# A change to a kernel

A Trainium2 kernel in Tile for eight cores. Each change is traced through the code before it is run; then its result is given, and at the end why.

## The inputs

From the reference program:

~~~python
kernel_name = 'mk_xattn_seq_d1_seqx_r4_64a91f'
~~~

The reference program's inputs, by name, type and shape, before any split over the cores:

~~~text
x: bfloat16 [16, 112, 320]
ctx_2048: bfloat16 [16, 375, 512]
fside_S_0: bfloat16 [112]
L0_xattn_W_q: bfloat16 [320, 320]
L0_xattn_W_k: bfloat16 [512, 320]
L0_xattn_W_v: bfloat16 [512, 320]
L0_xattn_W_k_ip: bfloat16 [512, 320]
L0_xattn_W_v_ip: bfloat16 [512, 320]
L0_xattn_W_out: bfloat16 [320, 320]
L0_xattn_b_out: bfloat16 [320]
~~~

## The kernel

This version passes the check below.

~~~python
from contextlib import ExitStack
from concourse import mybir
from concourse.bass import ds
from concourse.bass_primitives import MemoryType
from concourse.libnrt import (
    PhysicalAddress,
    get_dma_mask_from_physical,
    logical_to_physical_core_id,
)
F32 = mybir.dt.float32
BF = mybir.dt.bfloat16
ACT = mybir.ActivationFunctionType
ALU = mybir.AluOpType
AX = mybir.AxisListType
ET = mybir.EngineType
S, C, E, H, DH, T, NIP = 112, 320, 512, 20, 16, 371, 4
TB = 124
NT = (124, 124, 123)
VW_ = 21
CH = 4
CW = CH * S
CS = (128, 128, 64)
LSC = 2.0 ** 20
ZLO, ZHI = 2.0 ** -12, 2.0 ** 24
HC = C // 2
GROUPS = [list(range(8))]
def input_shard_spec():
    b8 = ("core_a", "core_b", "hbm")
    return {"x": (b8, None, None), "ctx_2048": (b8, None, None)}
def kernel(tc, ins, outs):
    nc = tc.nc
    x, ctx, fside = ins["x"], ins["ctx_2048"], ins["fside_S_0"]
    W = {k: ins["L0_xattn_" + k] for k in ("W_q", "W_k", "W_v", "W_k_ip", "W_v_ip", "W_out", "b_out")}
    out = outs[0]
    PE, V, A, G, SP = nc.tensor, nc.vector, nc.scalar, nc.gpsimd, nc.sync
    with ExitStack() as st:
        sb = st.enter_context(tc.sbuf_pool(name="sb", bufs=1))
        ps_s = st.enter_context(tc.psum_pool(name="ps_s", bufs=2))
        ps_y = st.enter_context(tc.psum_pool(name="ps_y", bufs=4))
        def t(shape, dt, name):
            return sb.tile(shape, dt, name=name)
        def bank(kind, shape, dt=F32):
            return {"s": ps_s, "y": ps_y}[kind].tile(shape, dt, name=kind)
        cx = [t([TB, 3, E], BF, f"cx{b}") for b in range(2)]
        ip_sb = t([8, E], BF, "ip_sb")
        wk = t([128, 4, C], BF, "wk")
        wv = t([128, 4, C + 8], BF, "wv")
        wki = t([128, 4, C], BF, "wki")
        wvi = t([128, 4, C], BF, "wvi")
        wq = t([128, 3, C], BF, "wq")
        wo = t([128, 3, C], BF, "wo")
        x_sb = t([S, 2, C], BF, "x_sb")
        fs_b = t([S, 1], BF, "fs_b")
        fs = t([S, 1], F32, "fs")
        wz = t([128, 512], BF, "wz")
        ident = t([128, 128], BF, "ident")
        m8 = t([128, 8], F32, "m8")
        m2 = t([128, 2], F32, "m2")
        sel = t([128, CH, CH], BF, "sel")
        NPT, NPR = 4, 3
        PT = [t([TB, 3, CW + 16], BF, f"PT{i}") for i in range(NPT)]
        PR = [t([TB, 3, CW + 16], BF, f"PR{i}") for i in range(NPR)]
        kT = [t([128, 3, 3 * TB + 4], BF, f"kT{b}") for b in range(2)]
        qb = [t([128, 3, 2, S], BF, f"qb{b}") for b in range(2)]
        va = [t([TB, 3, H, VW_], BF, f"va{b}") for b in range(2)]
        gat = [t([S, 7, C], BF, f"gat{b}") for b in range(2)]
        cT = [t([128, 4, 3 * TB], BF, f"cT{b}") for b in range(2)]
        U = [[t([TB, 3 * TB], BF, f"U{b}{i}") for i in range(3)] for b in range(2)]
        xT = t([128, 3, 2 * S], BF, "xT")
        qT = t([128, 3, 2 * S], BF, "qT")
        ipn = t([8, E], BF, "ipn")
        sq = t([8, E], F32, "sq")
        n2 = t([8, 1], F32, "n2")
        ipT = t([128, 4, 8], BF, "ipT")
        bdk = t([128, 3, 2, 8, 4], BF, "bdk")
        bdv = t([128, 3, 2, 8, 4], BF, "bdv")
        RW = CH * VW_ + CH
        rs = t([S, 10, RW], F32, "rs")
        w = [t([S, H], F32, f"w{b}") for b in range(2)]
        ez = [t([S, H], F32, f"ez{b}") for b in range(2)]
        rz = [t([S, H], F32, f"rz{b}") for b in range(2)]
        at = [t([S, H, DH], BF, f"at{b}") for b in range(2)]
        aT = [t([128, 3, S], BF, f"aT{b}") for b in range(2)]
        aip = t([S, 2, 80], F32, "aip")
        VWt = [t([97, C], BF, f"VW{b}") for b in range(2)]
        pbT = [t([97, S], BF, f"pbT{b}") for b in range(2)]
        zc = t([S, 10, CH], F32, "zc")
        zi = t([S, 10, CH], BF, "zi")
        zn = t([1, 10 * CH], F32, "zn")
        zs = t([1, 1], F32, "zs")
        ones = t([S, 1], BF, "ones")
        mr = t([S, CH], F32, "mr")
        pf = t([S, CH, T], BF, "pf")
        pts = t([TB, CH, 3, S], BF, "pts")
        kst = t([DH, CH, T + 1], BF, "kst")
        qst = t([DH, CH, S], BF, "qst")
        cxs = t([TB, 2, 3, E], BF, "cxs")
        vas = t([TB, 2, 3, H, VW_], BF, "vas")
        sqs = t([S, E], BF, "sqs")
        nst = t([S, CH], F32, "nst")
        pbx = t([80, S], BF, "pbx")
        nq = t([S, 10, CH], F32, "nq")
        dr = st.enter_context(tc.tile_pool(name="dr", bufs=1, space=MemoryType.DRAM))
        kd = dr.tile([2 * C, T + 1], BF, name="kd")
        qd = dr.tile([2 * C, S], BF, name="qd")
        osb = [t([S, C], BF, f"osb{b}") for b in range(2)]
        oview = out.rearrange("(r b) s c -> b s r c", b=2)
        def w512(w):
            return w[:, :].rearrange("(k p) c -> p k c", p=128)
        R = {}
        held = {}
        def setup():
            cv = [ctx[b, 0:372, :].rearrange("(p j) e -> p j e", j=3) for b in range(2)]
            A.preload_act_table_set("natural_log_exp_and_others")
            SP.dma_start(out=cx[0][:, 0, :], in_=cv[0][:, 0, :])
            SP.dma_start(out=cx[0][:, 1:3, :], in_=cv[0][:, 1:3, :])
            SP.dma_start(out=x_sb[:, 0, :], in_=x[0, :, :])
            SP.dma_start(out=wq[:, 0:2, :], in_=W["W_q"][0:256, :].rearrange("(k p) c -> p k c", p=128))
            SP.dma_start(out=wq[0:64, 2, :], in_=W["W_q"][256:320, :])
            for b in range(2):
                SP.dma_start(out=ip_sb[4 * b:4 * b + 4, :], in_=ctx[b, 371:375, :])
            SP.dma_start(out=wk[:], in_=w512(W["W_k"]))
            SP.dma_start(out=x_sb[:, 1, :], in_=x[1, :, :])
            SP.dma_start(out=wv[:, :, 0:C], in_=w512(W["W_v"]))
            SP.dma_start(out=cx[1][:], in_=cv[1])
            SP.dma_start(out=wki[:], in_=w512(W["W_k_ip"]))
            SP.dma_start(out=wvi[:], in_=w512(W["W_v_ip"]))
            SP.dma_start(out=wo[:, 0:2, :], in_=W["W_out"][0:256, :].rearrange("(k p) c -> p k c", p=128))
            SP.dma_start(out=wo[0:64, 2, :], in_=W["W_out"][256:320, :])
            V.memset(wz[:], 0.0)
            pz = bank("y", [128, 512])
            for _ in range(4):
                PE.matmul(pz[:], lhsT=wz[:, 0:128], rhs=wz[:], start=True, stop=True)
            G.memset(wq[64:128, 2, :].bitcast(F32), 0.0)
            G.memset(xT[64:128, 2, :].bitcast(F32), 0.0)
            G.memset(ident[:], 1.0)
            G.affine_select(out=ident[:], in_=ident[:], pattern=[[-1, 128]], compare_op=ALU.is_equal,
                            fill=0.0, base=0, channel_multiplier=1)
            G.memset(m8[:], DH ** -0.5)
            G.affine_select(out=m8[:], in_=m8[:], pattern=[[-16, 8]], compare_op=ALU.is_ge,
                            fill=0.0, base=0, channel_multiplier=1)
            G.affine_select(out=m8[:], in_=m8[:], pattern=[[16, 8]], compare_op=ALU.is_ge,
                            fill=0.0, base=15, channel_multiplier=-1)
            V.tensor_reduce(out=m2[:], in_=m8[:].rearrange("p (k s) -> p s k", s=2), axis=AX.X, op=ALU.add)
            G.dma_start(out=fs_b[:], in_=fside[:].unsqueeze(1))
            for b in range(2):
                G.memset(VWt[b][64:96, :].bitcast(F32), 0.0)
                G.memset(pbT[b][64:96, :].bitcast(F32), 0.0)
                G.memset(pbT[b][96:97, :], 1.0)
                G.dma_start(out=VWt[b][96:97, :], in_=W["b_out"][:].unsqueeze(0))
            for p_ in PT + PR:
                G.memset(p_[:, :, CW:CW + 16], 0.0)
            for b in range(2):
                G.memset(va[b][:, :, :, 16:17], 1.0)
                G.memset(kT[b][:, :, 3 * TB:], 0.0)
            G.memset(ones[:], 1.0)
            G.memset(sel[:], 0.0)
            G.memset(sel[:].rearrange("p a b -> p (a b)")[:, 0:CH * CH:CH + 1], 1.0)
            held["cc"] = st.enter_context(tc.collective(replica_groups=GROUPS, shared_outs=[g[:] for g in gat], sems=3))
            G.tensor_copy(out=fs[:], in_=fs_b[:])
        def ctr_half(b, pc, half, js=(0, 1, 2)):
            for j in js:
                for k in (2 * half, 2 * half + 1):
                    PE.transpose(pc[half][:, k % 2, j * TB:(j + 1) * TB], cx[b][:, j, 128 * k:128 * (k + 1)], ident[0:TB, 0:TB])
        def cev(b, pc, half, eng):
            (V.tensor_copy if eng is V else A.copy)(out=cT[b][:, 2 * half:2 * half + 2, :], in_=pc[half][:])
        def xtrans(b, kind="y"):
            bs = slice(b * S, (b + 1) * S)
            px = bank(kind, [128, 3, S], BF)
            for k in range(3):
                PE.transpose(px[0:CS[k], k, :], x_sb[:, b, 128 * k:128 * k + CS[k]], ident[0:S, 0:S])
            V.tensor_copy(out=xT[:, 0:2, bs], in_=px[:, 0:2, :])
            V.tensor_copy(out=xT[0:64, 2, bs], in_=px[0:64, 2, :])
        def qproj(b, kind="y"):
            bs = slice(b * S, (b + 1) * S)
            pq = bank(kind, [128, 3, S])
            for i in range(3):
                for k in range(3):
                    PE.matmul(pq[0:CS[i], i, :], lhsT=wq[:, k, 128 * i:128 * i + CS[i]], rhs=xT[:, k, bs],
                              start=k == 0, stop=k == 2)
            A.copy(out=qT[:, 0:2, bs], in_=pq[:, 0:2, :])
            A.copy(out=qT[0:64, 2, bs], in_=pq[0:64, 2, :])
        def qblk(b, eng, i0, i1):
            bs = slice(b * S, (b + 1) * S)
            n, m = CS[i0], i1 - i0
            eng.tensor_tensor(out=qb[b][0:n, i0:i1], in0=qT[0:n, i0:i1, bs].unsqueeze(2).broadcast_to([n, m, 2, S]),
                              in1=m2[0:n, :].unsqueeze(1).unsqueeze(3).broadcast_to([n, m, 2, S]), op=ALU.mult)
        def kproj(b, i, kind="y"):
            pk = bank(kind, [128, 420])[:, 0:3 * TB]
            for k in range(4):
                PE.matmul(pk[0:CS[i]], lhsT=wk[:, k, 128 * i:128 * i + CS[i]], rhs=cT[b][:, k, :], start=k == 0, stop=k == 3)
            A.copy(out=kT[b][0:CS[i], i, 0:3 * TB], in_=pk[0:CS[i]])
        def gram(b, i, kind="y"):
            pg = held["pg", b, i] = bank(kind, [TB, 3 * TB])
            for k in range(4):
                PE.matmul(pg[:, i * TB:], lhsT=cT[b][:, k, i * TB:(i + 1) * TB], rhs=cT[b][:, k, i * TB:], start=k == 0, stop=k == 3)
        def gevac(b, i):
            pg = held["pg", b, i]
            V.tensor_copy(out=U[b][i][:, i * TB:(i + 1) * TB], in_=pg[:, i * TB:(i + 1) * TB])
            if i < 2:
                A.mul(out=U[b][i][:, (i + 1) * TB:], in_=pg[:, (i + 1) * TB:], mul=2.0)
        def gram_(b, i):
            gram(b, i)
            gevac(b, i)
        def vproj(b, j, kind="y"):
            pv = bank(kind, [TB, C + 8])
            for k in range(4):
                PE.matmul(pv[:], lhsT=cT[b][:, k, j * TB:(j + 1) * TB], rhs=wv[:, k, :], start=k == 0, stop=k == 3)
            A.copy(out=va[b][:, j, :, 0:16], in_=pv[:, 0:C].rearrange("p (h d) -> p h d", d=16))
            V.tensor_copy(out=va[b][:, j, :, 17:21], in_=pv[:, C + 4 * b:C + 4 * b + 4].unsqueeze(1).broadcast_to([TB, H, 4]))
        def ip_sq():
            A.activation(out=sq[:], in_=ip_sb[:], func=ACT.Square, accum_out=n2[:])
        def ip_ln():
            V.tensor_scalar(out=n2[:], in0=n2[:], scalar1=1e-24, scalar2=None, op0=ALU.max)
            A.activation(out=n2[:], in_=n2[:], func=ACT.Ln, scale=LSC)
            A.activation(out=n2[:], in_=n2[:], func=ACT.Exp, scale=-0.5)
        def ip_nrm():
            V.tensor_scalar(out=ipn[:], in0=ip_sb[:], scalar1=n2[:], scalar2=0.5 * LSC, op0=ALU.mult, op1=ALU.mult)
        def ip_trans(kind="y"):
            pt = bank(kind, [128, 8, 8], BF)
            for k in range(4):
                PE.transpose(pt[:, k, :], ip_sb[:, 128 * k:128 * (k + 1)], ident[0:8, 0:8])
                PE.transpose(pt[:, 4 + k, :], ipn[:, 128 * k:128 * (k + 1)], ident[0:8, 0:8])
            V.tensor_copy(out=wv[:, :, C:C + 8], in_=pt[:, 4:8, :])
            V.tensor_copy(out=ipT[:], in_=pt[:, 0:4, :])
        def ip_kv(wt, bd, kind="y"):
            pk = bank(kind, [128, 3, 2, 4])
            for i in range(3):
                for k in range(4):
                    PE.matmul(pk[0:CS[i], i], lhsT=wt[:, k, 128 * i:128 * i + CS[i]], rhs=ipT[:, k, :], start=k == 0, stop=k == 3)
            for i in range(3):
                n, nh = CS[i], CS[i] // 16
                V.tensor_tensor(out=bd[0:n, i, :, 0:nh, :], in0=pk[0:n, i].unsqueeze(2).broadcast_to([n, 2, nh, 4]),
                                in1=m8[0:n, 0:nh].unsqueeze(1).unsqueeze(3).broadcast_to([n, 2, nh, 4]), op=ALU.mult)
        def ip_score(b, kind="y"):
            pa = bank(kind, [S, 80])
            for i in range(3):
                n, nh = CS[i], CS[i] // 16
                PE.matmul(pa[:, 32 * i:32 * i + 4 * nh], lhsT=qT[0:n, i, b * S:(b + 1) * S], rhs=bdk[0:n, i, b, 0:nh, :], start=True, stop=True)
            V.tensor_copy(out=aip[:, b, :], in_=pa[:])
        def ip_vw(b, late=False, kind="y"):
            pw = bank(kind, [80, C])
            for i in range(3):
                n, nh = CS[i], CS[i] // 16
                PE.matmul(pw[32 * i:32 * i + 4 * nh, :], lhsT=bdv[0:n, i, b, 0:nh, :], rhs=wo[0:n, i, :], start=True, stop=True)
            held["pw", b] = pw
            if not late:
                ip_vw_out(b)
        def ip_vw_out(b):
            A.mul(out=VWt[b][0:80, :], in_=held["pw", b][:], mul=DH ** 0.5)
        seq = [(b, c) for b in range(2) for c in range(5)]
        def score(ns, js):
            tiles = {n: bank("s", [128, 2, 512]) for n in ns}
            for j in js:
                o = (j - js[0]) * 2 * S
                for n in ns:
                    b, c = seq[n]
                    for p in range(2):
                        r = 64 * (c % 2) + 32 * p
                        PE.matmul(tiles[n][:, p, o:o + 2 * S], lhsT=kT[b][r:r + 32, c // 2, j * TB:j * TB + 128],
                                  rhs=qb[b][r:r + 32, c // 2, :, :], start=True, stop=True)
            for n in ns:
                for j in js:
                    o = (j - js[0]) * 2 * S
                    A.activation(out=PT[n % NPT][0:NT[j], j, 0:CW].rearrange("p (a f) -> p a f", a=2),
                                 in_=tiles[n][0:NT[j], :, o:o + 2 * S], func=ACT.Exp)
        def ymul(n, j, kind="y"):
            b, c = seq[n]
            P_, Q_ = PT[n % NPT], PR[n % NPR]
            y_ = bank(kind, [128, 512])
            for i2 in range(j + 1):
                PE.matmul(y_[0:NT[j], 0:CW], lhsT=U[b][i2][0:NT[i2], j * TB:j * TB + NT[j]],
                          rhs=P_[0:NT[i2], i2, 0:CW], start=i2 == 0, stop=i2 == j)
            V.tensor_tensor(out=Q_[0:NT[j], j, 0:CW], in0=y_[0:NT[j], 0:CW], in1=P_[0:NT[j], j, 0:CW], op=ALU.mult)
        def pv(r, n):
            b, c = seq[n]
            for hh in range(CH):
                for j in range(3):
                    PE.matmul(r[:, hh * VW_:(hh + 1) * VW_], lhsT=PT[n % NPT][0:NT[j], j, hh * S:hh * S + 128],
                              rhs=va[b][0:NT[j], j, CH * c + hh, :], start=j == 0, stop=j == 2)
        def pv_nsq(n, kind="y"):
            b, c = seq[n]
            r = bank(kind, [128, RW])
            pv(r, n)
            if 0 < n < 9:
                nsq(r[:, CH * VW_:], n - 1, (0,))
            m = RW if 0 < n < 9 else CH * VW_
            A.copy(out=rs[:, n, 0:m], in_=r[0:S, 0:m])
        def presum(n):
            Q_ = PR[n % NPR]
            G.tensor_tensor(out=Q_[:, 0, 0:CW], in0=Q_[:, 0, 0:CW], in1=Q_[:, 1, 0:CW], op=ALU.add)
            G.tensor_tensor(out=Q_[0:NT[2], 0, 0:CW], in0=Q_[0:NT[2], 0, 0:CW], in1=Q_[0:NT[2], 2, 0:CW], op=ALU.add)
        def nsq(q, n, js, first=True, last=True):
            for j in js:
                for hh in range(CH):
                    PE.matmul(q, lhsT=PR[n % NPR][0:NT[j], j, hh * S:hh * S + 128], rhs=sel[0:NT[j], hh, :],
                              start=first and j == js[0] and hh == 0, stop=last and j == js[-1] and hh == CH - 1)
        tl = [dict(fu=t([S, H, 4], F32, f"fu{b}"), mx=t([S, H], F32, f"mx{b}"), sm=t([S, H], F32, f"sm{b}"),
                   pb=t([S, H, 4], BF, f"pb{b}")) for b in range(2)]
        def rv(b, c0, c1):
            return rs[:, 5 * b + c0:5 * b + c1, 0:CH * VW_].rearrange("p c (h w) -> p c h w", w=VW_)
        def hv(x_, c0, c1):
            return x_[:, CH * c0:CH * c1].rearrange("p (c h) -> p c h", h=CH)
        def tail_ez(b, c0, c1):
            z = rv(b, c0, c1)[:, :, :, 16]
            V.scalar_tensor_tensor(out=hv(ez[b], c0, c1), in0=z, scalar=1e-24, in1=z, op0=ALU.mult, op1=ALU.mult)
        def tail_rz(b, c0, c1):
            V.reciprocal(out=hv(rz[b], c0, c1), in_=rv(b, c0, c1)[:, :, :, 16])
        def tail_a(b, c0, c1, eng):
            eng.tensor_tensor(out=at[b][:, CH * c0:CH * c1, :].rearrange("p (c h) d -> p c h d", h=CH), in0=rv(b, c0, c1)[:, :, :, 0:16],
                              in1=hv(rz[b], c0, c1).unsqueeze(3).broadcast_to([S, c1 - c0, CH, DH]), op=ALU.mult)
        def tail_w(b, c0, c1, src=None):
            if src is None:
                src = rs[:, 5 * b + c0 + 1:5 * b + c1 + 1, CH * VW_:]
            V.tensor_tensor(out=hv(w[b], c0, c1), in0=src, in1=hv(ez[b], c0, c1), op=ALU.max)
        def tail_ln(b):
            A.activation(out=w[b][:], in_=w[b][:], func=ACT.Ln, scale=LSC)
            A.activation(out=w[b][:], in_=w[b][:], func=ACT.Exp, scale=-0.5)
        def tail_at(b, i0, i1, kind="y"):
            pa = bank(kind, [128, 3, S], BF)
            for i in range(i0, i1):
                PE.transpose(pa[0:CS[i], i, :], at[b][:, 8 * i:8 * i + CS[i] // 16, :], ident[0:S, 0:S])
            if i0 == 0:
                A.copy(out=aT[b][:, 0:2, :], in_=pa[:, 0:2, :])
            if i1 == 3:
                A.copy(out=aT[b][0:64, 2, :], in_=pa[0:64, 2, :])
        def tail_c1(b):
            d = tl[b]
            fu = d["fu"]
            V.tensor_tensor(out=fu[:].rearrange("p (c h) n -> p c h n", h=CH), in0=rv(b, 0, 5)[:, :, :, 17:21],
                            in1=hv(w[b], 0, 5).unsqueeze(3).broadcast_to([S, 5, CH, 4]), op=ALU.mult)
        def tail_c2(b):
            fu = tl[b]["fu"]
            V.tensor_tensor(out=fu[:], in0=fu[:], in1=aip[:, b, :].rearrange("p (h n) -> p h n", n=4), op=ALU.add)
        def tail_c3(b):
            d = tl[b]
            mx = d["mx"]
            V.tensor_reduce(out=mx[:], in_=d["fu"][:], axis=AX.X, op=ALU.max)
        def tail_c4(b):
            d = tl[b]
            fu = d["fu"]
            V.tensor_tensor(out=fu[:], in0=fu[:], in1=d["mx"][:].unsqueeze(2).broadcast_to([S, H, 4]), op=ALU.subtract)
        def tail_ex(b):
            fu = tl[b]["fu"]
            A.activation(out=fu[:], in_=fu[:], func=ACT.Exp)
        def tail_d1(b):
            d = tl[b]
            sm = d["sm"]
            V.tensor_reduce(out=sm[:], in_=d["fu"][:], axis=AX.X, op=ALU.add)
        def tail_d2(b):
            sm = tl[b]["sm"]
            V.reciprocal(out=sm[:], in_=sm[:])
        def tail_d3g(b):
            d = tl[b]
            G.tensor_scalar(out=d["sm"][:], in0=d["sm"][:], scalar1=fs[:], scalar2=None, op0=ALU.mult)
            G.tensor_tensor(out=d["pb"][:], in0=d["fu"][:], in1=d["sm"][:].unsqueeze(2).broadcast_to([S, H, 4]), op=ALU.mult)
        def tail_d3(b):
            d = tl[b]
            pb = d["pb"]
            V.scalar_tensor_tensor(out=pb[:], in0=d["fu"][:], scalar=fs[:], in1=d["sm"][:].unsqueeze(2).broadcast_to([S, H, 4]),
                                   op0=ALU.mult, op1=ALU.mult)
        def tail_pt(b, kind="y", via=None):
            d = tl[b]
            pp = bank(kind, [80, S], BF)
            PE.transpose(pp[:], d["pb"][:], ident[0:S, 0:S])
            if via is not None:
                V.tensor_copy(out=via[:], in_=pp[:])
                G.tensor_copy(out=pbT[b][0:80, :], in_=via[:])
                return
            (V.tensor_copy if b else A.copy)(out=pbT[b][0:80, :], in_=pp[:])
        def tail_o(b, kind="y"):
            tl[b]["po"] = [bank(kind, [S, HC]) for _ in range(2)]
            tail_ox(b)
        def tail_ox(b):
            po = tl[b]["po"]
            for v in range(2):
                PE.matmul(po[v][:], lhsT=ident[0:S, 0:S], rhs=x_sb[:, b, HC * v:HC * v + HC], start=True, stop=False)
        def tail_oa(b, i0, i1):
            for i in range(i0, i1):
                for v in range(2):
                    PE.matmul(tl[b]["po"][v][:], lhsT=aT[b][0:CS[i], i, :], rhs=wo[0:CS[i], i, HC * v:HC * v + HC],
                              start=False, stop=False)
        def tail_e(b):
            d = tl[b]
            po = d["po"]
            for v in range(2):
                PE.matmul(po[v][:], lhsT=pbT[b][:], rhs=VWt[b][:, HC * v:HC * v + HC], start=False, stop=True)
            A.copy(out=osb[b][:, 0:HC], in_=po[0][:])
            (V.tensor_copy if b else A.copy)(out=osb[b][:, HC:C], in_=po[1][:])
        def z_excess(c0, c1):
            z = rs[:, c0:c1, 0:CH * VW_].rearrange("p c (h w) -> p c h w", w=VW_)[:, :, :, 16]
            G.tensor_scalar(out=zc[:, c0:c1], in0=z, scalar1=ZLO, scalar2=ZHI, op0=ALU.max, op1=ALU.min)
            G.tensor_tensor(out=zi[:, c0:c1], in0=zc[:, c0:c1], in1=z, op=ALU.subtract)
        def z_sum():
            pc = bank("y", [1, 10 * CH])
            PE.matmul(pc[:], lhsT=ones[:], rhs=zi[:], start=True, stop=True)
            A.activation(out=zn[:], in_=pc[:], func=ACT.Copy, accum_out=zs[:])
        def z_load():
            return nc.values_load(zs[:].bitcast(mybir.dt.int32), engines=(ET.PE, ET.DVE, ET.Activation, ET.Pool, ET.SP),
                                  skip_runtime_bounds_check_because="only compared, never used as an address")
        def redo():
            for b in range(2):
                for src, dst, c0, c1 in ((kT[b], kd, 0, T + 1), (qT, qd, b * S, (b + 1) * S)):
                    r0 = b * C
                    A.dma_start(out=dst[r0:r0 + 256, :].rearrange("(i p) t -> p i t", p=128), in_=src[:, 0:2, c0:c1])
                    A.dma_start(out=dst[r0 + 256:r0 + C, :], in_=src[0:64, 2, c0:c1])
                V.tensor_copy(out=cxs[:, b], in_=cx[b][:])
                V.tensor_copy(out=vas[:, b], in_=va[b][:])
            with tc.For_i(0, 2) as b:
                with tc.For_i(0, 5) as c:
                    redo_chunk(b, c, b * 5 + c)
            for b in range(2):
                tail_ez(b, 0, 5)
                tail_w(b, 0, 5, nq[:, 5 * b:5 * b + 5, :])
                tail_ln(b)
                tail_rz(b, 0, 5)
                tail_a(b, 0, 5, V)
                for f in (tail_c1, tail_c2, tail_c3, tail_c4, tail_ex):
                    f(b)
            tail_at(0, 0, 3, "s")
            tail_at(1, 0, 3, "s")
            for po in tl[0]["po"]:
                PE.matmul(po[:], lhsT=wz[:, 0:S], rhs=wz[:, 0:HC], start=False, stop=True)
            tail_ox(0)
            tail_oa(0, 0, 3)
            for f in (tail_d1, tail_d2, tail_d3):
                f(0)
            tail_pt(0, "s", via=pbx)
        def redo_chunk(b, c, n):
            A.dma_start(out=kst[:], in_=kd[ds(n * 64, 64), :].rearrange("(h d) t -> d h t", d=DH))
            A.dma_start(out=qst[:], in_=qd[ds(n * 64, 64), :].rearrange("(h d) s -> d h s", d=DH))
            f = bank("s", [128, 2, 512])
            r, p_s = f[0:S, 0, 0:CH * VW_].rearrange("p (h w) -> p h w", w=VW_), f[0:S, 1, 0:T]
            for h in range(CH):
                PE.matmul(p_s, lhsT=qst[:, h, :], rhs=kst[:, h, 0:T], start=True, stop=True)
                V.tensor_reduce(out=mr[:, h:h + 1], in_=p_s, axis=AX.X, op=ALU.max)
                V.tensor_scalar(out=mr[:, h:h + 1], in0=mr[:, h:h + 1], scalar1=-(DH ** -0.5), scalar2=None, op0=ALU.mult)
                A.activation(out=pf[:, h, :], in_=p_s, func=ACT.Exp, bias=mr[:, h:h + 1], scale=DH ** -0.5)
                p_t = bank("s", [TB, 3, S], BF)
                for j in range(3):
                    PE.transpose(p_t[0:NT[j], j, :], pf[:, h, j * TB:j * TB + NT[j]], ident[0:S, 0:S])
                A.copy(out=pts[:, h, 0:2, :], in_=p_t[:, 0:2, :])
                A.copy(out=pts[0:NT[2], h, 2, :], in_=p_t[0:NT[2], 2, :])
                p_c = bank("s", [S, E])
                for j in range(3):
                    PE.matmul(p_c[:], lhsT=pts[0:NT[j], h, j, :], rhs=cxs[0:NT[j], ds(b, 1), j, :], start=j == 0, stop=j == 2)
                A.activation(out=sqs[:], in_=p_c[:], func=ACT.Square, accum_out=nst[:, h:h + 1])
            for h in range(CH):
                for j in range(3):
                    PE.matmul(r[:, h, :], lhsT=pts[0:NT[j], h, j, :], rhs=vas[0:NT[j], ds(b, 1), j, ds(c * CH + h, 1), :],
                              start=j == 0, stop=j == 2)
            V.tensor_copy(out=rs[:, ds(n, 1), 0:CH * VW_], in_=f[0:S, 0:1, 0:CH * VW_])
            V.tensor_copy(out=nq[:, ds(n, 1), :], in_=nst[:].unsqueeze(1))
        def warm(n, w=CW, kind="s"):
            pz = bank(kind, [128, 512])
            for _ in range(n):
                PE.matmul(pz[:, 0:w], lhsT=wz[:, 0:128], rhs=wz[:, 0:w], start=True, stop=True)
        def send(b):
            cc = held["cc"]
            recv = cc.sems[b]
            for arm in tc.SwitchCoreId([ET.Pool, ET.SP]):
                base = arm.logical - arm.logical % 8
                rank = arm.logical % 8
                phys = [logical_to_physical_core_id(base + r, arm.node_id_4, trn_type="TRN2") for r in range(8)]
                assert phys[rank] == arm.pa.phys
                if rank == 0:
                    cc.wait_entry_barrier(synchronizes=[gat[b][:]])
                    n = sum(bin(get_dma_mask_from_physical(phys[r], phys[0])).count("1") for r in range(1, 8))
                    cc.wait_inc(recv, n, acquire=[gat[b][:]])
                    SP.dma_start(out=oview[b][:, 0, :], in_=osb[b][:])
                    SP.dma_start(out=oview[b][:, 1:8, :], in_=gat[b][:])
                else:
                    mask = get_dma_mask_from_physical(phys[rank], phys[0])
                    pa = PhysicalAddress.from_phys(phys[0], node_id=arm.node_id_4)
                    cc.remote_dma(gat[b][:, rank - 1, :], osb[b][:], remote_sem=recv, pid=pa.pnc, routing_id=pa.rid,
                                  dma_engine_mask=mask, local_sem=cc.sems[2])
                    if b == 1:
                        cc.wait_inc(cc.sems[2], 2 * bin(mask).count("1"), acquire_for_writing=[o[:] for o in osb],
                                    block_collective=True)
        with tc.manual_schedule(engines={ET.PE, ET.DVE, ET.Activation, ET.Pool, ET.SP}):
            setup()
            pc0 = [bank("s", [128, 2, 3 * TB], BF) for _ in range(2)]
            ctr_half(0, pc0, 0, (0,))
            ctr_half(0, pc0, 1, (0,))
            ctr_half(0, pc0, 0, (1, 2))
            cev(0, pc0, 0, V)
            ctr_half(0, pc0, 1, (1, 2))
            cev(0, pc0, 1, A)
            ip_sq()
            xtrans(0)
            gram(0, 0)
            qproj(0)
            gevac(0, 0)
            ip_ln()
            qblk(0, V, 0, 2)
            kproj(0, 0)
            ip_nrm()
            gram(0, 1)
            gram(0, 2)
            gevac(0, 1)
            gevac(0, 2)
            xtrans(1)
            score((0, 1), (0, 1))
            ip_trans()
            qblk(0, V, 2, 3)
            qproj(1)
            qblk(1, G, 0, 2)
            qblk(1, G, 2, 3)
            vproj(0, 0)
            vproj(0, 1)
            vproj(0, 2)
            score((0, 1), (2,))
            def f_ct1(half):
                if half == 0:
                    held["pc"] = [bank("y", [128, 2, 3 * TB], BF) for i in range(2)]
                ctr_half(1, held["pc"], half)
                cev(1, held["pc"], half, (V, A)[half])
            fill = {
                (0, 0): lambda: kproj(0, 1),
                (0, 2): lambda: f_ct1(0),
                (0, 3): lambda: f_ct1(1),
                (1, 0): lambda: score((2, 3), (0, 1)),
                (1, 1): lambda: kproj(0, 2),
                (1, 2): lambda: kproj(1, 0),
                (1, 3): lambda: score((2, 3), (2,)),
                (2, 0): lambda: gram_(1, 0),
                (2, 2): lambda: gram_(1, 1),
                (3, 0): lambda: (score((4,), (0, 1)), score((4,), (2,))),
                (3, 1): lambda: gram_(1, 2),
                (3, 2): lambda: vproj(1, 0),
                (4, 0): lambda: score((5, 6), (0, 1)),
                (4, 1): lambda: vproj(1, 1),
                (4, 2): lambda: vproj(1, 2),
                (4, 3): lambda: (score((5, 6), (2,))),
                (5, 0): lambda: kproj(1, 1),
                (5, 1): lambda: (tail_ez(0, 0, 5), tail_rz(0, 0, 5), tail_a(0, 0, 5, G)),
                (5, 2): lambda: ip_kv(wki, bdk),
                (5, 3): lambda: ip_kv(wvi, bdv),
                (6, 0): lambda: (tail_w(0, 0, 5), score((7, 8), (0, 1))),
                (6, 1): lambda: (tail_ln(0), kproj(1, 2)),
                (6, 2): lambda: (tail_c1(0), ip_score(0)),
                (6, 3): lambda: (tail_c2(0), score((7, 8), (2,))),
                (7, 0): lambda: (tail_c3(0), ip_score(1)),
                (7, 1): lambda: tail_c4(0),
                (7, 2): lambda: tail_ex(0),
                (7, 3): lambda: tail_d1(0),
                (8, 0): lambda: (score((9,), (0, 1)), score((9,), (2,)), tail_d2(0)),
                (8, 1): lambda: tail_d3g(0),
                (8, 2): lambda: tail_at(0, 0, 3),
            }
            for n in range(9):
                def slot(k):
                    if (n, k) in fill:
                        fill[n, k]()
                ymul(n, 0)
                slot(0)
                ymul(n, 1)
                slot(1)
                ymul(n, 2)
                slot(2)
                if n < 8:
                    pv_nsq(n)
                if n < 8:
                    presum(n)
                slot(3)
            ymul(9, 0)
            pv_nsq(8, "s")
            z_excess(0, 8)
            tail_rz(1, 0, 4)
            ymul(9, 1)
            tail_a(1, 0, 4, G)
            ymul(9, 2)
            pv_nsq(9, "s")
            z_excess(8, 10)
            tail_pt(0, "s")
            q9 = bank("y", [128, 2, CH])
            nsq(q9[:, 0, :], 8, (0, 1, 2))
            nsq(q9[:, 1, :], 9, (0, 1), last=False)
            tail_ez(1, 0, 5)
            tail_rz(1, 4, 5)
            tail_a(1, 4, 5, G)
            tail_w(1, 0, 3)
            nsq(q9[:, 1, :], 9, (2,), first=False)
            tail_w(1, 3, 5, q9[0:S])
            tail_ln(1)
            ip_vw(0, late=True, kind="s")
            z_sum()
            ip_vw_out(0)
            tail_at(1, 0, 3)
            tail_o(0)
            tail_oa(0, 0, 3)
            tail_c1(1)
            tail_c2(1)
            tail_c3(1)
            tail_c4(1)
            warm(1, 128)
            zv = z_load()
            tail_ex(1)
            with tc.If(zv != 0, preferred_fallthrough_block=True):
                redo()
            tail_e(0)
            send(0)
            ip_vw(1)
            tail_o(1, "s")
            tail_d1(1)
            tail_d2(1)
            tail_d3(1)
            tail_pt(1)
            tail_oa(1, 0, 3)
            tail_e(1)
            send(1)
~~~

## The check

Each version is built for the chip and then run in the instruction-level simulator with its race detector on. The run must end, and the outputs must be finite and agree with the reference within bounds. A version can fail by a data race, a semaphore race, a deadlock, NaN or inf, wrong values, a read of memory that it has not written, or a refusal by the build. The simulator fills memory that was never written with NaN and refuses most reads of bytes that still belong to an earlier tile. Tile gives a tile its slot at its first write; tiles of one tag take their slots in the order in which the code first writes them, while other ready work may be reordered; a deadlock over slots is found when the kernel is built.

## Change 1, to the kernel above

~~~diff
--- before.py
+++ after.py
@@ -176,15 +176,24 @@
             pq = bank(kind, [128, 3, S])
             for i in range(3):
                 for k in range(3):
-                    PE.matmul(pq[0:CS[i], i, :], lhsT=wq[:, k, 128 * i:128 * i + CS[i]], rhs=xT[:, k, bs],
-                              start=k == 0, stop=k == 2)
+                    for h in range(b + 1 if i == 2 else 1):
+                        PE.matmul(pq[64 * h:64 * h + CS[i], i, :], lhsT=wq[:, k, 128 * i:128 * i + CS[i]], rhs=xT[:, k, bs],
+                                  start=k == 0, stop=k == 2)
             A.copy(out=qT[:, 0:2, bs], in_=pq[:, 0:2, :])
-            A.copy(out=qT[0:64, 2, bs], in_=pq[0:64, 2, :])
+            A.copy(out=qT[0:64 + 64 * b, 2, bs], in_=pq[0:64 + 64 * b, 2, :])
         def qblk(b, eng, i0, i1):
             bs = slice(b * S, (b + 1) * S)
-            n, m = CS[i0], i1 - i0
-            eng.tensor_tensor(out=qb[b][0:n, i0:i1], in0=qT[0:n, i0:i1, bs].unsqueeze(2).broadcast_to([n, m, 2, S]),
-                              in1=m2[0:n, :].unsqueeze(1).unsqueeze(3).broadcast_to([n, m, 2, S]), op=ALU.mult)
+            r, m = (slice(64 * b, 64 * b + 64) if i0 == 2 else slice(0, 128)), i1 - i0
+            n = r.stop - r.start
+            eng.tensor_tensor(out=qb[b][r, i0:i1], in0=qT[r, i0:i1, bs].unsqueeze(2).broadcast_to([n, m, 2, S]),
+                              in1=m2[r, :].unsqueeze(1).unsqueeze(3).broadcast_to([n, m, 2, S]), op=ALU.mult)
+        def kproj2():
+            pk = [bank("y", [128, 420])[:, 0:3 * TB] for _ in range(2)]
+            for k in range(4):
+                for b in range(2):
+                    PE.matmul(pk[b][64 * b:64 * b + 64], lhsT=wk[:, k, 256:C], rhs=cT[b][:, k, :], start=k == 0, stop=k == 3)
+            for b in range(2):
+                A.copy(out=kT[b][64 * b:64 * b + 64, 2, 0:3 * TB], in_=pk[b][64 * b:64 * b + 64])
         def kproj(b, i, kind="y"):
             pk = bank(kind, [128, 420])[:, 0:3 * TB]
             for k in range(4):
@@ -248,7 +257,9 @@
                 ip_vw_out(b)
         def ip_vw_out(b):
             A.mul(out=VWt[b][0:80, :], in_=held["pw", b][:], mul=DH ** 0.5)
-        seq = [(b, c) for b in range(2) for c in range(5)]
+        seq = [(0, c) for c in range(5)] + [(1, c) for c in range(4, -1, -1)]
+        def row0(b, c):
+            return 64 * b if c == 4 else 64 * (c % 2)
         def score(ns, js):
             tiles = {n: bank("s", [128, 2, 512]) for n in ns}
             for j in js:
@@ -256,7 +267,7 @@
                 for n in ns:
                     b, c = seq[n]
                     for p in range(2):
-                        r = 64 * (c % 2) + 32 * p
+                        r = row0(b, c) + 32 * p
                         PE.matmul(tiles[n][:, p, o:o + 2 * S], lhsT=kT[b][r:r + 32, c // 2, j * TB:j * TB + 128],
                                   rhs=qb[b][r:r + 32, c // 2, :, :], start=True, stop=True)
             for n in ns:
@@ -285,7 +296,7 @@
             if 0 < n < 9:
                 nsq(r[:, CH * VW_:], n - 1, (0,))
             m = RW if 0 < n < 9 else CH * VW_
-            A.copy(out=rs[:, n, 0:m], in_=r[0:S, 0:m])
+            A.copy(out=rs[:, 5 * b + c, 0:m], in_=r[0:S, 0:m])
         def presum(n):
             Q_ = PR[n % NPR]
             G.tensor_tensor(out=Q_[:, 0, 0:CW], in0=Q_[:, 0, 0:CW], in1=Q_[:, 1, 0:CW], op=ALU.add)
@@ -311,7 +322,8 @@
                               in1=hv(rz[b], c0, c1).unsqueeze(3).broadcast_to([S, c1 - c0, CH, DH]), op=ALU.mult)
         def tail_w(b, c0, c1, src=None):
             if src is None:
-                src = rs[:, 5 * b + c0 + 1:5 * b + c1 + 1, CH * VW_:]
+                o = 5 * b + (-1 if b else 1)
+                src = rs[:, o + c0:o + c1, CH * VW_:]
             V.tensor_tensor(out=hv(w[b], c0, c1), in0=src, in1=hv(ez[b], c0, c1), op=ALU.max)
         def tail_ln(b):
             A.activation(out=w[b][:], in_=w[b][:], func=ACT.Ln, scale=LSC)
@@ -400,10 +412,10 @@
                                   skip_runtime_bounds_check_because="only compared, never used as an address")
         def redo():
             for b in range(2):
-                for src, dst, c0, c1 in ((kT[b], kd, 0, T + 1), (qT, qd, b * S, (b + 1) * S)):
+                for src, dst, c0, c1, t0 in ((kT[b], kd, 0, T + 1, 64 * b), (qT, qd, b * S, (b + 1) * S, 0)):
                     r0 = b * C
                     A.dma_start(out=dst[r0:r0 + 256, :].rearrange("(i p) t -> p i t", p=128), in_=src[:, 0:2, c0:c1])
-                    A.dma_start(out=dst[r0 + 256:r0 + C, :], in_=src[0:64, 2, c0:c1])
+                    A.dma_start(out=dst[r0 + 256:r0 + C, :], in_=src[t0:t0 + 64, 2, c0:c1])
                 V.tensor_copy(out=cxs[:, b], in_=cx[b][:])
                 V.tensor_copy(out=vas[:, b], in_=va[b][:])
             with tc.For_i(0, 2) as b:
@@ -520,31 +532,30 @@
                 (0, 2): lambda: f_ct1(0),
                 (0, 3): lambda: f_ct1(1),
                 (1, 0): lambda: score((2, 3), (0, 1)),
-                (1, 1): lambda: kproj(0, 2),
-                (1, 2): lambda: kproj(1, 0),
+                (1, 1): lambda: kproj2(),
                 (1, 3): lambda: score((2, 3), (2,)),
                 (2, 0): lambda: gram_(1, 0),
+                (2, 1): lambda: kproj(1, 1),
                 (2, 2): lambda: gram_(1, 1),
-                (3, 0): lambda: (score((4,), (0, 1)), score((4,), (2,))),
+                (3, 0): lambda: score((4, 5), (0, 1)),
                 (3, 1): lambda: gram_(1, 2),
                 (3, 2): lambda: vproj(1, 0),
-                (4, 0): lambda: score((5, 6), (0, 1)),
+                (3, 3): lambda: score((4, 5), (2,)),
                 (4, 1): lambda: vproj(1, 1),
                 (4, 2): lambda: vproj(1, 2),
-                (4, 3): lambda: (score((5, 6), (2,))),
-                (5, 0): lambda: kproj(1, 1),
-                (5, 1): lambda: (tail_ez(0, 0, 5), tail_rz(0, 0, 5), tail_a(0, 0, 5, G)),
+                (5, 0): lambda: score((6, 7), (0, 1)),
+                (5, 1): lambda: (tail_ez(0, 0, 5), tail_rz(0, 0, 5), tail_a(0, 0, 5, G), kproj(1, 0)),
                 (5, 2): lambda: ip_kv(wki, bdk),
-                (5, 3): lambda: ip_kv(wvi, bdv),
-                (6, 0): lambda: (tail_w(0, 0, 5), score((7, 8), (0, 1))),
-                (6, 1): lambda: (tail_ln(0), kproj(1, 2)),
+                (5, 3): lambda: (score((6, 7), (2,)), ip_kv(wvi, bdv)),
+                (6, 0): lambda: (tail_w(0, 0, 4), tail_w(0, 4, 5, rs[:, 9:10, CH * VW_:])),
+                (6, 1): lambda: tail_ln(0),
                 (6, 2): lambda: (tail_c1(0), ip_score(0)),
-                (6, 3): lambda: (tail_c2(0), score((7, 8), (2,))),
+                (6, 3): lambda: (tail_c2(0), score((8, 9), (0, 1))),
+                (7, 3): lambda: (tail_d1(0), score((8, 9), (2,))),
                 (7, 0): lambda: (tail_c3(0), ip_score(1)),
                 (7, 1): lambda: tail_c4(0),
                 (7, 2): lambda: tail_ex(0),
-                (7, 3): lambda: tail_d1(0),
-                (8, 0): lambda: (score((9,), (0, 1)), score((9,), (2,)), tail_d2(0)),
+                (8, 0): lambda: tail_d2(0),
                 (8, 1): lambda: tail_d3g(0),
                 (8, 2): lambda: tail_at(0, 0, 3),
             }
@@ -565,23 +576,24 @@
                 slot(3)
             ymul(9, 0)
             pv_nsq(8, "s")
-            z_excess(0, 8)
-            tail_rz(1, 0, 4)
+            z_excess(0, 5)
+            z_excess(7, 10)
+            tail_rz(1, 1, 5)
             ymul(9, 1)
-            tail_a(1, 0, 4, G)
+            tail_a(1, 1, 5, G)
             ymul(9, 2)
             pv_nsq(9, "s")
-            z_excess(8, 10)
+            z_excess(5, 7)
             tail_pt(0, "s")
             q9 = bank("y", [128, 2, CH])
-            nsq(q9[:, 0, :], 8, (0, 1, 2))
-            nsq(q9[:, 1, :], 9, (0, 1), last=False)
+            nsq(q9[:, 1, :], 8, (0, 1, 2))
+            nsq(q9[:, 0, :], 9, (0, 1), last=False)
             tail_ez(1, 0, 5)
-            tail_rz(1, 4, 5)
-            tail_a(1, 4, 5, G)
-            tail_w(1, 0, 3)
-            nsq(q9[:, 1, :], 9, (2,), first=False)
-            tail_w(1, 3, 5, q9[0:S])
+            tail_rz(1, 0, 1)
+            tail_a(1, 0, 1, G)
+            tail_w(1, 2, 5)
+            nsq(q9[:, 0, :], 9, (2,), first=False)
+            tail_w(1, 0, 2, q9[0:S])
             tail_ln(1)
             ip_vw(0, late=True, kind="s")
             z_sum()
~~~

### Trace

1. Hunks in order.
 - `qproj`: at b=1, i=2 each k step issues two matmuls, to `pq` rows 0:64 and 64:128. The copy fills `qT[0:128, 2, bs]`.
 - `qblk`: tile 2 uses rows 64b:64b+64.
 - `kproj2`: two "y" tiles, writing `kT[b][64b:64b+64, 2, 0:372]`.
 - `seq`: b=1 runs c=4..0. `row0` gives c=4 the row 64b.
 - `pv_nsq`: writes `rs[:, 5*b+c]`. `tail_w` has source offset -1 for b=1.
 - `redo`: source row `t0`.
 - `fill`: moved `kproj`, `score` and tail work.
 - Ending: `z_excess`, `tail_rz`, `tail_a`, `tail_w` ranges and the q9 columns change.

2. Does the second half of `pq` disturb the first? `pq` is [128,3,112] fp32, 1344 bytes, one bank. At i=2, b=1 the issue order is k=0 h=0 start, k=0 h=1 start, k=1 h=0, k=1 h=1, k=2 h=0, k=2 h=1. Two groups are open in one bank, h=0 on quadrants 0,1 and h=1 on quadrants 2,3. The Trainium skill's page "PSUM — Partial Sum Buffer" states that a start clears bits only over the bank times the quadrants written, and that groups in different quadrants are independent. So h=1's start leaves h=0's bits set. Columns of i=0 and i=1 lose bits but keep data, and their groups are finished. K is 128 for both, so they are column tiles of one row tile, and M=64 at start 64 is a legal position. Rows 64:128 of `wq[:,2]` and `xT[:,2]` are memset to zero. Both halves receive the same heads 16..19.

3. Is q at rows 64:128 masked rightly? `m8[p,k]` is nonzero for 16k <= p <= 16k+15, and `m2[p,s]` sums k of parity s. Row 64 has k=4, parity 0; row 80 has k=5, parity 1. Row 0 and row 16 have the same parities. Thus `qb[1][64:128, 2]` holds the proper mask. G reads and writes SBUF only, and the shapes are [64,1,2,112] on all three operands. For b=0, r is 0:64 and for i0=0 it is 0:128, as before.

4. Does `kproj2` have its inputs and slots? It runs at (1,1). `cT[1]` is written by `f_ct1` at (0,2) and (0,3), and `cT[0]` in the prologue. Each tile is 420 fp32, 1680 bytes, one bank; first writes come in order b=0 then b=1, as allocated. Both are held before either copy, with four y slots; the older occupants are ymul tiles whose V reads wait on nothing later. The start flags go to separate banks. It closes without a cycle.

5. Who writes each k and q row before score?
 - n=4 (0,4): `kT[0][0:64,2]`, `qb[0][0:64,2]`.
 - n=5 (1,4): r=64,96, `kT[1][64:128,2]` from `kproj2`, `qb[1][64:128,2]` from `qblk(1, G, 2, 3)`.
 - n=6,7 (c=3,2): tile 1, `kproj(1,1)` at (2,1), score at (5,0).
 - n=8,9 (c=1,0): tile 0, `kproj(1,0)` at (5,1), score at (6,3).
 Columns 372:376 are memset for all partitions. The unwritten halves, `kT[1][0:64,2,0:372]` and `kT[0][64:128,2,0:372]`, have no reader in score.

6. Could two row tiles now meet in one bank? In score (4,5) the rows are 0,32 for n=4 and 64,96 for n=5, and `[128, 2, 512]` gives each p its own bank. (6,7) uses 64,96 and 0,32; (8,9) likewise. Each bank sees one row tile over j=0,1, at columns 0 and 224. A reused slot waits for its Exp reads. Four banks s plus four banks y remain eight.

7. Is a PT buffer overwritten early?
 - (3,0) writes PT[0], PT[1], whose users n=0,1 finished in trips 0,1.
 - (5,0) writes PT[2], PT[3], users n=2,3 finished.
 - (6,3) writes PT[0], PT[1], users n=4,5, finished by `pv_nsq(5)`.
 The j=2 parts arrive at (3,3), (5,3), (7,3), before `ymul(4,2)`, `ymul(6,2)`, `ymul(8,2)` in program order. First trip: (1,3) precedes trip 2. `U[1]` is complete at (3,1) and `va[1]` at (4,2), before trip 5.

8. Where do the norms land? `pv_nsq(n)` carries the norm of n-1. n=1..4 fill rs[1..4] with c=0..3 of b=0, matching `tail_w(0, 0, 4)`. n=5 writes rs[9] with the norm of n=4, which `tail_w(0, 4, 5, rs[:, 9:10, ...])` reads at (6,0), after trip 5. n=6 writes rs[8] with c=4, n=7 rs[7] with c=3, n=8 rs[6] with c=2. `tail_w(1, 2, 5)` has o=4 and reads rs[6:9], the right order. n=9 writes only 84 columns of rs[5]; its extra four are unread.

9. q9: column 1 gets n=8 (c=1) and column 0 gets n=9 (c=0), and `tail_w(1, 0, 2, q9[0:S])` maps index to c directly. The start for column 0 clears bits after column 1 is finished, so column 1's data stays. No other matmul touches this bank before the last `first=False` part, so column 0 accumulates. PR[2] and PR[0] hold n=8 and n=9 unsummed, and js cover 0,1,2.

10. Ending ranges: after `pv_nsq(8)`, rs[0:5] and rs[6:10] are written. `z_excess(0,5)` and `z_excess(7,10)` read those; `z_excess(5,7)` follows `pv_nsq(9)`, which writes rs[5]. The union is 0:10, so `zi` is full at `z_sum`. `tail_rz(1,1,5)` reads rs[6:10], and `tail_rz(1,0,1)` reads rs[5] afterwards. The `tail_a` ranges pair with them and cover all of `at[1]`.

11. Redo: `kT[1][64:128, 2, 0:372]` goes to kd rows 576:640, and q comes from `qT[0:64,2]`, written in both batches. `redo_chunk` stores rs and nq at the natural n, and `tail_w` reads nq naturally. `ip_score(1)` reads `qT[0:64, 2]`, also written by h=0.

12. Weighing: no fault was met. The riskiest new access is the pair of open groups in `pq`, closed by `pq[64 * h:64 * h + CS[i], i, :]`, which puts them in disjoint quadrants. Next is the reordered `rs`, closed by `o = 5 * b + (-1 if b else 1)` and the explicit rs[9] source. The forecast is a pass.

Verdict before the run: it passes the check (chance of passing: 88 in 100).

### Result

The version passed the check.

## Why change 1 passed

A near version read memory that it had not written, or went out of bounds:

~~~text
concourse.bass_interp.WorkerFailure: Worker process crashed during simulation: 1 (exit code 1), 2 (exit code 1), 3 (exit code 1), 4 (exit code 1), 5 (exit code 1), 6 (exit code 1), 7 (exit code 1), 8 (exit code 1)
Worker 1 raised RuntimeError: Attempt to read data for sbuf tensor rs_151 (id: 54) accessed memory that's partially uninitialized
(The other workers' errors are in this exception's `raised`, and on stderr.)
~~~

From that version to this one:

~~~diff
--- before.py
+++ after.py
@@ -577,5 +577,5 @@
             ymul(9, 0)
             pv_nsq(8, "s")
-            z_excess(0, 6)
+            z_excess(0, 5)
             z_excess(7, 10)
             tail_rz(1, 1, 5)
~~~

Reversing `seq` for the second batch makes `n = 9` the chunk b=1, c=0. With `A.copy(out=rs[:, 5 * b + c, 0:m]` the last `pv_nsq` therefore writes row 5 of `rs`, and `pv_nsq(8, "s")` writes row 6. Between those two calls rows 0 to 4 and 6 to 9 are written, and row 5 is not.

The changed ending respects this hole. `z_excess(0, 5)` and `z_excess(7, 10)` stand before `pv_nsq(9, "s")`, and `z_excess(5, 7)` stands after it. Together they cover all ten rows, so `zi` is complete at `z_sum`. `tail_rz(1, 1, 5)` reads rows 6 to 9, and row 5 waits for `tail_rz(1, 0, 1)`.

The near version differs only in `z_excess(0, 6)`. Its slice `rs[:, 0:6, ...]` takes in row 5 one `pv_nsq` too early, and `rs` is one buffer that nothing else fills before then. The message names `rs_151` as "partially uninitialized", which fits: five of the six rows were written. The rule that decides is the stated check, that a read of never-written memory fails. In the older order, row 5 was written at n=5, so `z_excess(0, 8)` before `pv_nsq(9)` was safe there.

On a chip. No chip run of this version is shown, and a pass in the simulator leaves that open.

The trace in hindsight. The forecast was right. Step 10 decided it: it listed the written rows as rs[0:5] and rs[6:10] and matched each range to them, which is the place where the near version broke. Steps 8 and 9 soundly settle the norm rows and the q9 columns.

Step 4 is false in "the older occupants are ymul tiles whose V reads wait on nothing later". The last four "y" tiles to be first written before `kproj2` are `r` of `pv_nsq(0)`, the second `pc` tile, and the tiles of `ymul(1, 0)` and `ymul(1, 1)`. The two oldest are read by A, in `A.copy(out=rs...` and `cev` with A. Both reads precede `kproj2` in the code, and the build found no cycle.

To carry over. When a change reverses the order in which chunks fill a shared buffer, list which rows are written at each early partial read and match every slice to that list; the last row written may now lie in the middle.
